# A change to a kernel

A Trainium2 kernel in raw Bass. Each change is traced through the code before it is run; then its result is given, and at the end why.

## The inputs

From the reference program:

~~~python
kernel_name = 'mk_seq_preln_d1_jaxref_r8_f4f777'
_drawn_inputs = setup_inputs
def setup_inputs(seed: int=0):
    np.random.seed(seed)
    _w = jnp.asarray
    def _L0_attn_setup():
        import jax, jax.numpy as jnp
        import numpy as np
        import math
        D = 128
        H = 16
        HEAD_D = D // H
        T = 256
        B = 4
        key = jax.random.key(seed)
        k1, k2, k3 = jax.random.split(key, 3)
        x = jax.random.normal(k1, (B, T, D), dtype=jnp.float32)
        w_attn = jax.random.normal(k2, (D, D + 2 * HEAD_D), dtype=jnp.float32) * (1.0 / math.sqrt(D))
        w_proj = jax.random.normal(k3, (D, D), dtype=jnp.float32) * (1.0 / math.sqrt(D))
        return {'x': x, 'w_attn': w_attn, 'w_proj': w_proj}
    _L0_attn_in = _L0_attn_setup()
    def _L0_ffn_setup():
        import jax, jax.numpy as jnp
        import numpy as np
        DIM = 128
        HEADS = 8
        NUM_EXPERTS = 8192
        NUM_KEYS = 32
        DIM_KEY = 64
        TOPK = 16
        def _rmsnorm(v, g):
            scale = jnp.sqrt(jnp.asarray(v.shape[-1], v.dtype))
            n = jnp.maximum(jnp.linalg.norm(v, axis=-1, keepdims=True), 1e-12)
            return v / n * g * scale
        key = jax.random.key(seed)
        ks = jax.random.split(key, 6)
        B, N = (2, 64)
        x = jax.random.normal(ks[0], (B, N, DIM), dtype=jnp.float32)
        gamma = jnp.ones((DIM,), dtype=jnp.float32)
        wq = jax.random.normal(ks[1], (2 * HEADS * DIM_KEY, DIM), dtype=jnp.float32) * 0.02
        keys = jax.random.normal(ks[2], (HEADS, NUM_KEYS, 2, DIM_KEY), dtype=jnp.float32) * 0.02
        table_down = jax.random.normal(ks[3], (NUM_EXPERTS, DIM), dtype=jnp.float32) * 0.02
        table_up = jax.random.normal(ks[4], (NUM_EXPERTS, DIM), dtype=jnp.float32) * 0.02
        return {'x': x, 'gamma': gamma, 'wq': wq, 'keys': keys, 'table_down': table_down, 'table_up': table_up}
    _L0_ffn_in = _L0_ffn_setup()
    _d = {'L0_attn_x': _L0_attn_in['x'], 'L0_attn_w_attn': _L0_attn_in['w_attn'], 'L0_attn_w_proj': _L0_attn_in['w_proj'], 'L0_ffn_gamma': _L0_ffn_in['gamma'], 'L0_ffn_wq': _L0_ffn_in['wq'], 'L0_ffn_keys': _L0_ffn_in['keys'], 'L0_ffn_table_down': _L0_ffn_in['table_down'], 'L0_ffn_table_up': _L0_ffn_in['table_up']}
    _x0 = _d['L0_attn_x']
    _d['L0_attn_x'] = jax.random.normal(jax.random.fold_in(jax.random.key(seed), 1), (16, 256, 128), dtype=_x0.dtype)
    del _x0
    return _d
def setup_inputs(seed=0):
    import zlib
    import numpy as np
    out = dict(_drawn_inputs(seed))
    spreads = {'L0_ffn_gamma': (1.0, 0.6)}
    factors = {'L0_ffn_wq': 8.0, 'L0_ffn_keys': 8.0, 'L0_ffn_table_down': 8.0, 'L0_ffn_table_up': 8.0}
    for name, (base, spread) in spreads.items():
        noise = np.random.default_rng([zlib.crc32(name.encode()), seed]).standard_normal(out[name].shape)
        drawn = base * np.exp(spread * noise) if base else spread * noise
        out[name] = jnp.asarray(drawn.astype(out[name].dtype))
    for name, factor in factors.items():
        out[name] = (out[name] * factor).astype(out[name].dtype)
    return out
~~~

## The kernel

This version passes the check below. Parts that the changes do not touch are left out, as marked.

~~~python
import concourse.bass as bass
from concourse import mybir
from contextlib import ExitStack
FP32 = mybir.dt.float32
BF16 = mybir.dt.bfloat16
FP16 = mybir.dt.float16
ALU = mybir.AluOpType
ACT = mybir.ActivationFunctionType
AX = mybir.AxisListType
P = 128
BATCHES, T, D = 16, 256, 128
TILES = T // P
H, HD = 16, 8
FH, KEYS, DK = 8, 32, 64
EXPERTS = KEYS * KEYS
CH = EXPERTS // P
TOPK = 16
LISTS = 2 * FH
LN_EPS = 1e-5
MASKED = -float(2 ** 100)
LOWEST = -3.0e38
SIM_PEAK = float(2 ** 15)
Q_PIECE = (0, 0, 0, 1, 1, 2)
K_PIECE = (0, 1, 2, 0, 1, 0)
STACK = len(Q_PIECE) * HD
RANKED = 8
NEAR_BLOCKS = ((0, 2, 1, 7), (2, 2, 1, 4))
FAR_BLOCK = (4, 4, 1, 2)
NEAR = KEYS + sum(na * nb for _, na, _, nb in NEAR_BLOCKS)
PAIRS = NEAR + FAR_BLOCK[1] * FAR_BLOCK[3] + KEYS
RANK_X, RANK_Y = 23, 31
BANK = 512
MAX_STEPS = 12
BUFS = 3
def later(batch):
    return not isinstance(batch, int) or batch > 0
def held(eng, value):
    return value if isinstance(value, int) else eng.to_reg(value)
def build(nc, x, w_attn, w_proj, gamma, wq, keys, down, up, consts, out):
    ctx = ExitStack()
    with ctx:
        def sb(name, shape, dt=FP32):
            return ctx.enter_context(nc.sbuf_tensor(name, shape, dt))
        raised = {}
        def signal(name, per_batch=1):
            sem = ctx.enter_context(nc.semaphore(name))
            raised[sem] = per_batch
            return sem
        def at(sem, batch, n):
            return batch * raised[sem] + n
        def every(sem, batch):
            return at(sem, batch, raised[sem])
        q_scratch = nc.dram_tensor("q_scratch", (P, 3, T), BF16, kind="Internal").ap()
        SEL = P + 2 * BANK + T
# ... lines 55 to 62 left out
        wa = sb("wa", [P, D + 2 * HD])
# ... lines 64 to 71 left out
        rstd1 = sb("rstd1", [P, TILES])
        half_neg = sb("half_neg", [P, TILES])
        ln_tmp = sb("ln_tmp", [P, TILES])
        xhat = sb("xhat", [P, TILES, D])
        xhat_t = sb("xhat_t", [P, T])
        qk_piece = sb("qk_piece", [P, 3, 2 * T], BF16)
        qk_rest = sb("qk_rest", [P, 2 * T])
        v_next = sb("v_next", [P, TILES, HD])
        q_stack = sb("q_stack", [P, H, T], BF16)
        k_stack = sb("k_stack", [P, T], BF16)
        q_ahead = sb("q_ahead", [P, H, T], BF16)
        k_ahead = sb("k_ahead", [P, T], BF16)
        v_blocks = sb("v_blocks", [P, TILES, 4 * (32 + HD)])
# ... lines 85 to 130 left out
        consts_f, wqs, keyt, wkey_sq, all_ones = [
            prob[:, :, :].rearrange("p a b -> p (a b)")[0:rows, end - width:end] for rows, width, end in (
                (P, SEL + EXPERTS, SEL + EXPERTS), (DK, LISTS * D, 6 * EXPERTS), (DK, LISTS * KEYS, 13 * BANK),
                (P, LISTS * KEYS, 14 * BANK), (P, P, 15 * BANK))]
        score = [ctx.enter_context(nc.psum_tensor(f"score{n}", [P, EXPERTS], FP32)) for n in range(BUFS)]
        att = [score[2][:, n * BANK:(n + 1) * BANK] for n in range(2)]
        misc = [ctx.enter_context(nc.psum_tensor(f"misc{n}", [P, BANK], FP32)) for n in range(2)]
# ... lines 138 to 144 left out
        setup_dve = signal("setup_dve")
# ... lines 146 to 153 left out
        xhat_tp = signal("xhat_tp")
        xhat_t_made = signal("xhat_t_made")
        qk_made = signal("qk_made")
        v_made = signal("v_made")
        qk_high = signal("qk_high")
        qk_rest_made = signal("qk_rest_made")
        qk_middle = signal("qk_middle")
        qk_low = signal("qk_low")
        v_next_made = signal("v_next_made")
        scratch_in = signal("scratch_in", 16)
        stack_in = signal("stack_in", 16 * 2 * len(Q_PIECE))
        ahead_in = signal("ahead_in", 16 * 2 * len(Q_PIECE))
        max_scores = signal("max_scores", MAX_STEPS)
# ... lines 167 to 196 left out
        KEY_STEPS = LISTS + FH
        SUM_STEPS = len(NEAR_BLOCKS) + 3
        PAIR_STEPS = SUM_STEPS + 3 * FH
        size_made = signal("size_made")
        cut_made = signal("cut_made")
        key_step = signal("key_step", TILES * KEY_STEPS)
        top_placed = signal("top_placed", 2)
# ... lines 204 to 224 left out
        def schedule(eng, prologue, iteration):
            prologue()
            iteration(0, d=False, f=True, a=True, m=True, p=True)
            with eng.Fori(1, BATCHES - 3) as i:
                iteration(i, d=True, f=True, a=True, m=True, p=True)
            iteration(BATCHES - 3, d=True, f=True, a=True, m=True, p=False)
            iteration(BATCHES - 2, d=True, f=True, a=True, m=False, p=False)
            iteration(BATCHES - 1, d=True, f=True, a=False, m=False, p=False)
            iteration(BATCHES, d=True, f=False, a=False, m=False, p=False)
# ... lines 234 to 314 left out
            def store(b):
                value = held(eng, every(fin_made, b))
                eng.wait_ge(setup_dve, 1)
                eng.wait_ge(fin_made, value)
                eng.dma_start(out_v[b], fin[:, :, :]).then_inc(out_stored, 16)
# ... lines 320 to 344 left out
            def iteration(i, d, f, a, m, p):
                if d and f:
                    age_x2(i - 1)
                if a:
                    load_residual(i + 1)
                if p:
                    load_x(i + 3)
                if f:
                    copy_x2(i)
                if a:
                    keep_xn(i)
                if m:
                    stack_pieces(i + 2)
                    place_max_row(i + 2)
                if p:
                    store_pieces(i + 3)
                    look_ahead(i + 3)
                if d:
                    store(i - 1)
# ... lines 364 to 366 left out
        def _(eng):
            def make_xhat(b):
                eng.wait_ge(ln1_step, every(ln1_step, b))
                if later(b):
                    eng.wait_ge(xhat_made, at(xhat_made, b, 0))
                eng.tensor_tensor(rstd1[:, :], ln_tmp[:, :], half_neg[:, :], ALU.pow).then_inc(rstd1_made, 1)
                if later(b):
                    eng.wait_ge(xhat_tp, at(xhat_tp, b, 0))
                eng.tensor_tensor(xhat[:, :, :], xin[:, :, :], mv1[:, :, 0:1].broadcast_to([P, TILES, D]),
                                  ALU.subtract).then_inc(x_centred, 1)
                eng.wait_ge(rstd1_made, every(rstd1_made, b))
                eng.wait_ge(x_centred, every(x_centred, b))
                eng.tensor_tensor(xhat[:, :, :], xhat[:, :, :], rstd1[:, :].unsqueeze(2).broadcast_to([P, TILES, D]),
                                  ALU.mult).then_inc(xhat_made, 1)
            def qk_low_piece(b):
                eng.wait_ge(qk_middle, every(qk_middle, b))
                if later(b):
                    eng.wait_ge(stack_in, at(stack_in, b, 0))
                    eng.wait_ge(ahead_in, at(ahead_in, b, 0))
                    eng.wait_ge(scratch_in, at(scratch_in, b, 0))
                eng.tensor_tensor(qk_piece[:, 2, :], qk_rest[:, :], qk_piece[:, 1, :],
                                  ALU.subtract).then_inc(qk_low, 1)
            def make_xn(b):
                eng.wait_ge(ln2_step, every(ln2_step, b))
                if later(b):
                    eng.wait_ge(xn_made, at(xn_made, b, 0))
                if later(b):
                    eng.wait_ge(xn_tp, at(xn_tp, b, 0))
                eng.tensor_tensor(scale2[:, :], bounded[:, :], half_neg[:, :], ALU.pow).then_inc(scale2_made, 1)
                value = held(eng, every(scale2_made, b))
                eng.wait_ge(setup_pool, 1)
                eng.wait_ge(scale2_made, value)
                for j in range(TILES):
                    eng.tensor_scalar(xn[:, j, :], x2[:, j, :], mv2[:, j, 0:1], scale2[:, j:j + 1],
                                      ALU.subtract, ALU.mult).then_inc(xn_made, 1)
            def sim_low_piece(b, j):
                eng.wait_ge(sim_high, at(sim_high, b, j + 1))
                if later(b):
                    eng.wait_ge(piece_tp, at(piece_tp, b, 0))
                v = sim[:, j, :].rearrange("p (h k) -> p h k", h=FH)
                eng.tensor_tensor(pieces[:, j, :, 1, :], v, pieces[:, j, :, 0, :],
                                  ALU.subtract).then_inc(sim_low, 1)
            def add_head(b, j, h):
                eng.wait_ge(prob_masked, at(prob_masked, b, j * FH + h + 1))
                if h == 1:
                    if later(b):
                        eng.wait_ge(acc_tp, at(acc_tp, b, 0))
                    so_far = prob[:, j * FH, :]
                else:
                    eng.wait_ge(acc_added, at(acc_added, b, j * (FH - 1) + h - 1))
                    so_far = acc[:, j, :]
                eng.tensor_tensor(acc[:, j, :], so_far, prob[:, j * FH + h, :], ALU.add).then_inc(acc_added, 1)
            def prologue():
# ... lines 420 to 422 left out
                eng.memset(all_ones[:, :], 1.0).then_inc(setup_pool, 1)
                eng.wait_ge(setup_pool, 4)
                eng.memset(one_blocks[:, :].rearrange("p (m w) -> p m w", m=4)[:, :, 0:HD],
                           1.0).then_inc(setup_pool, 1)
                make_xhat(0)
                make_xhat(1)
                qk_low_piece(0)
                qk_low_piece(1)
                make_xhat(2)
                eng.wait_ge(unit_step, 3)
                eng.tensor_tensor(unit_inv[:, :], unit[:, :], half_neg[:, 0:1], ALU.pow).then_inc(unit_step, 1)
                make_xn(0)
                sim_low_piece(0, 0)
                sim_low_piece(0, 1)
                qk_low_piece(2)
            def iteration(i, d, f, a, m, p):
                if a:
                    make_xn(i + 1)
                if p:
                    make_xhat(i + 3)
                if f:
                    add_head(i, 0, 1)
                    add_head(i, 0, 2)
                    add_head(i, 0, 3)
                if p:
                    qk_low_piece(i + 3)
                if f:
                    for h in range(4, FH):
                        add_head(i, 0, h)
                if f and a:
                    for h in range(1, FH):
                        add_head(i, 1, h)
                if a:
                    sim_low_piece(i + 1, 0)
                    sim_low_piece(i + 1, 1)
            schedule(eng, prologue, iteration)
        @block.scalar
        def _(eng):
            def xhat_back(b):
                eng.wait_ge(xhat_tp, every(xhat_tp, b))
                if later(b):
                    eng.wait_ge(v_made, at(v_made, b, 0))
                eng.activation(xhat_t[:, :], misc[1][:, 0:T], ACT.Copy).then_inc(xhat_t_made, 1)
            def qk_high_piece(b):
                eng.wait_ge(qk_made, every(qk_made, b))
                if later(b):
                    eng.wait_ge(stack_in, at(stack_in, b, 0))
                    eng.wait_ge(ahead_in, at(ahead_in, b, 0))
                    eng.wait_ge(scratch_in, at(scratch_in, b, 0))
                eng.activation(qk_piece[:, 0, :], misc[1][:, :], ACT.Copy).then_inc(qk_high, 1)
            def qk_middle_piece(b):
                eng.wait_ge(qk_rest_made, every(qk_rest_made, b))
                eng.activation(qk_piece[:, 1, :], qk_rest[:, :], ACT.Copy).then_inc(qk_middle, 1)
            def v_back(b):
                eng.wait_ge(v_made, every(v_made, b))
                if later(b):
                    eng.wait_ge(v_copied, at(v_copied, b, 0))
                eng.activation(v_next[:, :, :], misc[0][:, 0:TILES * HD].rearrange("p (j e) -> p j e", e=HD),
                               ACT.Copy).then_inc(v_next_made, 1)
            def copy_v(b):
                if later(b):
                    eng.wait_ge(av_made, at(av_made, b, 0))
                else:
                    eng.wait_ge(setup_pool, 5)
                eng.wait_ge(v_next_made, every(v_next_made, b))
                eng.activation(v_blocks[:, :, :].rearrange("p j (m w) -> p j m w", m=4)[:, :, :, 0:HD],
                               v_next[:, :, :].unsqueeze(2).broadcast_to([P, TILES, 4, HD]),
                               ACT.Copy).then_inc(v_copied, 1)
            def max_scores_back(b, u):
                eng.wait_ge(max_scores, at(max_scores, b, u + 1))
                if u == 0 and later(b):
                    eng.wait_ge(max_step, at(max_step, b, 0))
                if u < 4:
                    dst = halves[0][:, 4 * u:4 * u + 4, 0, :]
                    src = att[u % 2][:, :].rearrange("p (h k) -> p h k", h=4)
                else:
                    dst = late_scores[:, 2 * (u - 4):2 * (u - 3), :].rearrange("p h k -> p (h k)")
                    src = att[u % 2][:, :]
                eng.activation(dst, src, ACT.Copy).then_inc(max_kept, 1)
            def max_back(b):
                eng.wait_ge(max_tp, every(max_tp, b))
                if later(b):
                    eng.wait_ge(max_row_in, at(max_row_in, b, 0))
                eng.activation(max_t[:, :], misc[0][0:H * TILES, 0:P], ACT.Copy).then_inc(max_t_made, 1)
            def att_exp(b, u):
                if u == 0 and later(b):
                    eng.wait_ge(av_made, at(av_made, b, 0))
                eng.wait_ge(att_scores, at(att_scores, b, u + 1))
                if u < 8:
                    dst = probs0[:, 2 * u:2 * u + 2, :].rearrange("p h t -> p (h t)")
                else:
                    dst = probs1[:, 4 * (u - 8):4 * (u - 7), :].rearrange("p h t -> p (h t)")
                eng.activation(dst, att[u % 2][:, :], ACT.Exp, scale=float(HD) ** -0.5).then_inc(att_probs, 1)
# ... lines 516 to 561 left out
            def log_sum(b, j):
                eng.wait_ge(total_made, at(total_made, b, j + 1))
                eng.activation(log_total[:, j, :], total[:, j, :], ACT.Ln).then_inc(log_made, 1)
            def pair_probs(b, j, h):
                g = j * FH + h
                if h == 0:
                    eng.wait_ge(lse_step, at(lse_step, b, j + 1))
                eng.wait_ge(scores_made, at(scores_made, b, g + 1))
                if later(b):
                    eng.wait_ge(acc_added, at(acc_added, b - 1, j * (FH - 1) + max(h, 1)))
                elif g == 0:
                    eng.wait_ge(setup_dve, 3)
                    eng.wait_ge(norms_made, 1)
                eng.activation(prob[:, g, :], score[g % BUFS][:, :], ACT.Exp, bias=neg_lse[:, j, h:h + 1],
                               scale=unit[:, :]).then_inc(prob_made, 1)
            def prologue():
                eng.preload_act_table_set("natural_log_exp_and_others")
                xhat_back(0)
                qk_high_piece(0)
                v_back(0)
                copy_v(0)
                qk_middle_piece(0)
                xhat_back(1)
                for u in range(MAX_STEPS):
                    max_scores_back(0, u)
                qk_high_piece(1)
                v_back(1)
                qk_middle_piece(1)
                max_back(0)
                for u in range(MAX_STEPS):
                    att_exp(0, u)
                xhat_back(2)
                invert_sums(0)
                for u in range(MAX_STEPS):
                    max_scores_back(1, u)
# ... lines 597 to 599 left out
                sim_high_piece(0, 0)
                sim_high_piece(0, 1)
                copy_v(1)
                qk_high_piece(2)
                v_back(2)
                qk_middle_piece(2)
                max_back(1)
            def iteration(i, d, f, a, m, p):
                if a:
                    for u in range(MAX_STEPS):
                        att_exp(i + 1, u)
                if d and f:
                    activate(i - 1, 0)
# ... lines 613 to 669 left out
                    qk_middle_piece(i + 3)
                if f:
                    pair_probs(i, 0, 7)
                if m:
                    max_back(i + 2)
                if f:
                    for h in range(FH):
                        pair_probs(i, 1, h)
            schedule(eng, prologue, iteration)
        @block.vector
        def _(eng):
            def ln1(b):
                eng.wait_ge(x_in, every(x_in, b))
                for j in range(TILES):
                    eng.bn_stats(stat1[:, j, :], xin[:, j, :]).then_inc(ln1_step, 1)
                value = held(eng, at(ln1_step, b, TILES))
                if later(b):
                    eng.wait_ge(setup_dve, 1)
                eng.wait_ge(ln1_step, value)
                for j in range(TILES):
                    eng.bn_aggr(mv1[:, j, :], stat1[:, j, :]).then_inc(ln1_step, 1)
                eng.wait_ge(ln1_step, at(ln1_step, b, 2 * TILES))
                if later(b):
                    eng.wait_ge(rstd1_made, at(rstd1_made, b, 0))
                eng.tensor_scalar(ln_tmp[:, :], mv1[:, :, 1], LN_EPS, None, ALU.add).then_inc(ln1_step, 1)
            def qk_remainder(b):
                eng.wait_ge(qk_high, every(qk_high, b))
                eng.wait_ge(qk_made, every(qk_made, b))
                if later(b):
                    eng.wait_ge(qk_low, at(qk_low, b, 0))
                eng.tensor_tensor(qk_rest[:, :], misc[1][:, :], qk_piece[:, 0, :],
                                  ALU.subtract).then_inc(qk_rest_made, 1)
            def fold_max(b, first, last):
                if first == 0:
                    eng.wait_ge(max_kept, every(max_kept, b))
                    eng.tensor_tensor(halves[0][:, :, 1, :], late_scores[:, :, 0:P], late_scores[:, :, P:T],
                                      ALU.max).then_inc(max_step, 1)
                for n in range(max(first, 1), min(last, 5)):
                    eng.wait_ge(max_step, at(max_step, b, n))
                    wide = halves[n - 1][:, :, :, :].rearrange("p h j k -> p (h j) k")
                    half = wide.shape[2] // 2
                    eng.tensor_tensor(halves[n][:, :, :, :].rearrange("p h j k -> p (h j) k"), wide[:, :, 0:half],
                                      wide[:, :, half:2 * half], ALU.max).then_inc(max_step, 1)
                if last < 6:
                    return
                eng.wait_ge(max_step, at(max_step, b, 5))
                if later(b):
                    eng.wait_ge(max_tp, at(max_tp, b, 0))
                eng.tensor_reduce(neg_max[:, :, :], halves[4][:, :, :, :], AX.X, ALU.max,
                                  negate=True).then_inc(max_step, 1)
            def make_y(b):
                eng.wait_ge(av_made, every(av_made, b))
                eng.wait_ge(y_inverse, every(y_inverse, b))
                eng.tensor_tensor(y_t[:, :], misc[0][:, 0:T], y_t[:, :], ALU.mult).then_inc(y_t_made, 1)
            def make_x2(b):
                eng.wait_ge(proj_made, every(proj_made, b))
                eng.wait_ge(xres_in, every(xres_in, b))
                if later(b):
                    eng.wait_ge(x2_copied, at(x2_copied, b, 0))
                if later(b):
                    eng.wait_ge(xn_made, at(xn_made, b, 0))
                eng.tensor_tensor(x2[:, :, :].rearrange("p j d -> p (j d)"),
                                  xres[:, :, :].rearrange("p j d -> p (j d)"),
                                  misc[1][:, 0:TILES * D], ALU.add).then_inc(x2_made, 1)
                eng.wait_ge(x2_made, every(x2_made, b))
                if later(b):
                    eng.wait_ge(scale2_made, at(scale2_made, b, 0))
                for j in range(TILES):
                    eng.bn_stats(stat2[:, j, :], x2[:, j, :]).then_inc(ln2_step, 1)
                value = held(eng, at(ln2_step, b, TILES))
                eng.wait_ge(setup_dve, 1)
                eng.wait_ge(ln2_step, value)
                for j in range(TILES):
                    eng.bn_aggr(mv2[:, j, :], stat2[:, j, :]).then_inc(ln2_step, 1)
                eng.wait_ge(ln2_step, at(ln2_step, b, 2 * TILES))
                eng.tensor_scalar(bounded[:, :], mv2[:, :, 1], LN_EPS, 1e-24 / D, ALU.add,
                                  ALU.mult).then_inc(ln2_step, 1)
                eng.wait_ge(ln2_step, at(ln2_step, b, 2 * TILES + 1))
                eng.tensor_tensor(bounded[:, :], mv2[:, :, 1], bounded[:, :], ALU.max).then_inc(ln2_step, 1)
            def select_keys(b, j):
                n = j * KEY_STEPS
                xs_of = [sim[:, j, 2 * h * KEYS:(2 * h + 1) * KEYS] for h in range(FH)]
                ys_of = [sim[:, j, (2 * h + 1) * KEYS:(2 * h + 2) * KEYS] for h in range(FH)]
                value = held(eng, at(sim_kept, b, j + 1))
                eng.wait_ge(setup_dve, 1)
                eng.wait_ge(sim_kept, value)
                for h in range(FH):
                    eng.max(ranked[:, j, h, RANK_Y:RANK_Y + RANKED], ys_of[h]).then_inc(key_step, 1)
                for h in range(FH):
                    eng.max(ranked[:, j, h, RANK_X:RANK_X + RANKED], xs_of[h]).then_inc(key_step, 1)
                value = held(eng, at(key_step, b, n + FH))
                eng.wait_ge(setup_dve, 1)
                eng.wait_ge(key_step, value)
                for h in range(FH):
                    eng.match_replace(left[:, j, h, :], ranked[:, j, h, RANK_Y:RANK_Y + RANKED], ys_of[h],
                                      LOWEST).then_inc(key_step, 1)
            def sum_pairs(b, j):
                eng.wait_ge(key_step, at(key_step, b, (j + 1) * KEY_STEPS))
                tops = ranked[:, j, :, RANK_X:RANK_Y + RANKED]
                tops_x = tops[:, :, 0:RANKED]
                placed = misc[1][:, 0:FH * 2 * RANKED].rearrange("p (h k) -> p h k", k=2 * RANKED)
                eng.tensor_copy(placed, tops).then_inc(top_placed, 1)
                eng.wait_ge(top_placed, at(top_placed, b, j + 1))
                tops = placed
                first_x, tops_y = tops[:, :, 0:1], tops[:, :, RANKED:2 * RANKED]
                xs = sim[:, j, :].rearrange("p (h a k) -> p h a k", a=2, k=KEYS)[:, :, 0, :]
                eng.tensor_tensor(near[:, :, 0:KEYS], xs, tops_y[:, :, 0:1].broadcast_to([P, FH, KEYS]),
# ... lines 777 to 820 left out
            def bound_sizes(b):
                ends = ranked[:, :, :, TOPK - 1:RANK_Y + RANKED:RANKED]
                eng.tensor_reduce(size[:, :, :], ends, AX.X, ALU.add,
                                  apply_absolute_value=True).then_inc(size_made, 1)
# ... lines 825 to 830 left out
            def sum_best(b, j):
                eng.wait_ge(exps_made, at(exps_made, b, j + 1))
                eng.tensor_reduce(total[:, j, :], exps[:, j, :, :], AX.X, ALU.add).then_inc(total_made, 1)
# ... lines 834 to 839 left out
            def mask(b, j, h):
                g = j * FH + h
                if g == 0:
                    eng.wait_ge(cut_made, every(cut_made, b))
                eng.wait_ge(prob_made, at(prob_made, b, g + 1))
                eng.scalar_tensor_tensor(prob[:, g, :], score[g % BUFS][:, :], cut[:, j, h:h + 1], prob[:, g, :],
                                         ALU.is_ge, ALU.mult).then_inc(prob_masked, 1)
# ... lines 847 to 863 left out
            def finish(b):
# ... lines 865 to 873 left out
                eng.tensor_tensor(fin[:, :, :].rearrange("p j d -> p (j d)"),
                                  residual[:, :, :].rearrange("p j d -> p (j d)"),
                                  misc[1][:, 0:TILES * D], ALU.add).then_inc(fin_made, 1)
            def prologue():
                for stack in (k_ahead, k_stack):
                    eng.memset(stack[:, :], 0.0).then_inc(stack_cleared, 1)
                for stack in (q_ahead, q_stack):
                    eng.memset(stack[:, :, :].rearrange("p h t -> p (h t)"), 0.0).then_inc(stack_cleared, 1)
                ln1(0)
                eng.wait_ge(consts_in, 16)
                eng.tensor_copy(cb[:, :], consts_f[:, 0:SEL]).then_inc(setup_dve, 1)
                eng.tensor_copy(ident_h[:, :], consts_f[:, 0:P]).then_inc(setup_dve, 1)
                eng.tensor_copy(sel[:, :], consts_f[:, SEL:SEL + EXPERTS]).then_inc(setup_dve, 1)
                qk_remainder(0)
                ln1(1)
                qk_remainder(1)
                fold_max(0, 0, 6)
                ln1(2)
                eng.wait_ge(wkey_made, 1)
                eng.tensor_scalar(wkey[:, :], score[0][:, BANK:2 * BANK], gam[:, 0:1], None,
                                  ALU.mult).then_inc(wkey_read, 1)
                eng.wait_ge(wkey_read, 1)
                eng.tensor_tensor(wkey_sq[:, :], wkey[:, :], wkey[:, :], ALU.mult).then_inc(unit_step, 1)
                eng.wait_ge(weights_in, 6 * 16)
                eng.tensor_scalar(wdt[:, :], wdt[:, :], gam[:, 0:1], None, ALU.mult).then_inc(setup_done, 1)
                eng.wait_ge(norms_made, 1)
                eng.tensor_reduce(unit[:, :], score[0][:, 0:BANK], AX.X, ALU.max).then_inc(unit_step, 1)
                eng.wait_ge(unit_step, 2)
                eng.tensor_scalar(unit[:, :], unit[:, :], 1e-30, D / SIM_PEAK ** 2, ALU.max,
                                  ALU.mult).then_inc(unit_step, 1)
                eng.wait_ge(unit_step, 4)
                eng.tensor_scalar(wkey[:, :], wkey[:, :], unit_inv[:, :], None, ALU.mult).then_inc(setup_done, 1)
                eng.reciprocal(unit[:, :], unit_inv[:, :]).then_inc(unit_step, 1)
                eng.wait_ge(unit_step, 5)
                eng.tensor_scalar(neg_unit[:, :], unit[:, :], -1.0, None, ALU.mult).then_inc(unit_step, 1)
                make_y(0)
                make_x2(0)
                fold_max(1, 0, 6)
                qk_remainder(2)
            def iteration(i, d, f, a, m, p):
                if f:
                    select_keys(i, 0)
                    select_keys(i, 1)
                    sum_pairs(i, 0)
                    select_pairs(i, 0)
# ... lines 919 to 950 left out
                    log_sum_exp(i, 1)
                    mask(i, 0, 1)
                    mask(i, 0, 2)
                    mask(i, 0, 3)
                    mask(i, 0, 4)
                    mask(i, 0, 5)
                if p:
                    qk_remainder(i + 3)
                if f:
                    mask(i, 0, 6)
                    mask(i, 0, 7)
                    mask(i, 1, 0)
                    if not a:
                        mask(i, 1, 1)
# ... lines 965 to 975 left out
        def _(eng):
            def fold_keys():
                eng.wait_ge(weights_in, 6 * 16)
                for l in range(LISTS):
                    ins = eng.matmul(score[0][:, BANK + l * KEYS:BANK + (l + 1) * KEYS], wqs[:, l * D:(l + 1) * D],
                                     keyt[:, l * KEYS:(l + 1) * KEYS], start=True, stop=True)
                ins.then_inc(wkey_made, 1)
            def two_transposes(bank, src, sig):
                for j in range(TILES):
                    ins = eng.transpose(bank[:, j * P:(j + 1) * P], src[:, j, :], ident[:, :])
                ins.then_inc(sig, 1)
            def xhat_transpose(b, reader, of_batch):
                eng.wait_ge(xhat_made, every(xhat_made, b))
                eng.wait_ge(reader, every(reader, of_batch))
                two_transposes(misc[1], xhat, xhat_tp)
            def project_qkv(b, reader, of_batch):
                eng.wait_ge(xhat_t_made, every(xhat_t_made, b))
                eng.wait_ge(reader, every(reader, of_batch))
                eng.matmul(misc[1][:, 0:T], wa[:, 0:D], xhat_t[:, :], start=True, stop=True)
                eng.matmul(misc[1][:, T:2 * T], wa[:, 2 * HD:D + 2 * HD], xhat_t[:, :],
                           start=True, stop=True).then_inc(qk_made, 1)
                for j in range(TILES):
                    ins = eng.matmul(misc[0][:, j * HD:(j + 1) * HD], xhat_t[:, j * P:(j + 1) * P],
                                     wa[:, D + HD:D + 2 * HD], start=True, stop=True)
                ins.then_inc(v_made, 1)
            def scores_for_max(b, u):
                if u == 0:
                    if later(b):
                        eng.wait_ge(att_probs, at(att_probs, b, 0))
                    eng.wait_ge(ahead_in, every(ahead_in, b))
                elif u > 1:
                    eng.wait_ge(max_kept, at(max_kept, b, u - 1))
                bank = att[u % 2]
                nh, nk, h0, j = (4, P, 4 * u, 0) if u < 4 else (2, T, 2 * (u - 4), 1)
                for n in range(nh):
                    eng.matmul(bank[:, n * nk:(n + 1) * nk], q_ahead[:, h0 + n, j * P:(j + 1) * P],
                               k_ahead[:, 0:nk], start=n == 0, stop=False)
                late = bank[:, :].rearrange("p (n k) -> p n k", k=nk)[:, :, nk - P:nk]
                ins = eng.matmul(late, ident_bf, mask_q[:, 0:nh, :], start=False, stop=True)
                ins.then_inc(max_scores, 1)
            def max_transpose(b, reader, of_batch):
                eng.wait_ge(max_step, every(max_step, b))
                eng.wait_ge(reader, every(reader, of_batch))
                eng.transpose(misc[0][0:H * TILES, 0:P], neg_max[:, :, :].rearrange("p h j -> p (h j)"),
                              ident[:, :]).then_inc(max_tp, 1)
            def scores_for_probs(b, u):
                if u == 0:
                    eng.wait_ge(stack_in, every(stack_in, b))
                    eng.wait_ge(max_row_in, every(max_row_in, b))
                    if not later(b):
                        eng.wait_ge(ones_in, 16)
                    if isinstance(b, int) and b < 2:
                        eng.wait_ge(max_kept, every(max_kept, b))
                    else:
                        eng.wait_ge(prob_masked, at(prob_masked, b - 2, TILES * FH - 1))
                elif u > 1:
                    eng.wait_ge(att_probs, at(att_probs, b, u - 1))
                bank = att[u % 2]
                if u < 8:
                    nq, k, q = T, k_stack[:, 0:P], q_stack[:, 2 * u:2 * u + 2, :]
                else:
                    nq, k, q = P, k_stack[:, P:T], q_stack[:, 4 * (u - 8):4 * (u - 7), P:T]
                eng.matmul(bank[:, :], k, q, start=True, stop=False)
                early = bank[:, :].rearrange("p (n t) -> p n t", t=nq)[:, :, 0:P]
                eng.matmul(early, ident_bf, mask_t[:, 0:BANK // nq, :], start=False, stop=True).then_inc(att_scores, 1)
            def weigh_values(b, j, reader, of_batch):
                if j == 0:
                    eng.wait_ge(v_copied, every(v_copied, b))
                    eng.wait_ge(reader, every(reader, of_batch))
                    eng.wait_ge(att_probs, at(att_probs, b, 8))
                else:
                    eng.wait_ge(att_probs, every(att_probs, b))
                for m in range(4):
                    for n in range(2):
                        for g in range(4):
                            block = (one_blocks[:, :] if n else v_blocks[:, j, :])[:, 32 * m:32 * m + 32]
                            rows = misc[0][32 * g:32 * g + 32, n * T:(n + 1) * T]
                            if j == 0:
                                eng.matmul(rows, block, probs0[:, 4 * g + m, :], start=m + n == 0, stop=False)
                            else:
                                ins = eng.matmul(rows[:, P:T], block, probs1[:, 4 * g + m, :], start=False,
                                                 stop=m + n == 4)
                if j == 1:
                    ins.then_inc(av_made, 1)
# ... lines 1060 to 1066 left out
            def xn_transpose(b, reader, of_batch):
                eng.wait_ge(xn_made, every(xn_made, b))
                eng.wait_ge(reader, every(reader, of_batch))
                two_transposes(misc[0], xn, xn_tp)
            def key_scores(b, j, reader, of_batch):
                eng.wait_ge(reader, every(reader, of_batch))
                eng.wait_ge(xn_t_made, every(xn_t_made, b))
                eng.matmul(misc[1 - j][:, :], xn_t[:, j * P:(j + 1) * P], wkey[:, :],
                           start=True, stop=True).then_inc(sim_made, 1)
# ... lines 1076 to 1096 left out
            def pair_scores(b, j, h, a, m):
                g = j * FH + h
                if h == 0:
                    eng.wait_ge(piece_t_made, at(piece_t_made, b, j + 1))
                if g < 2 and not a:
                    eng.wait_ge(act_made, at(act_made, b, g + 1))
                elif g < 2:
                    if later(b):
                        eng.wait_ge(gated, at(gated, b - 1, g + 1))
                elif g == 2 and m:
                    eng.wait_ge(max_kept, every(max_kept, b + 2))
                elif g == 2 and a:
                    eng.wait_ge(att_probs, every(att_probs, b + 1))
                elif g == 2:
                    eng.wait_ge(prob_masked, at(prob_masked, b - 1, TILES * FH - 1))
                else:
                    eng.wait_ge(prob_masked, at(prob_masked, b, g - 2))
                for half in range(2):
                    cols = slice(half * BANK, (half + 1) * BANK)
                    ins = eng.matmul(score[g % BUFS][:, cols], pieces_t[:, j, h, :], sel[:, cols],
                                     start=True, stop=True)
                ins.then_inc(scores_made, 1)
            def acc_transposes(b, j):
# ... lines 1120 to 1127 left out
                ins.then_inc(acc_tp, 1)
            def expert_output(b, j, chunks, reader, of_batch):
                if j == 0 and chunks[0] == 0:
                    eng.wait_ge(reader, every(reader, of_batch))
                eng.wait_ge(gated, at(gated, b, j + 1))
                for c in chunks:
                    ins = eng.matmul(misc[1][:, j * D:(j + 1) * D], gated_t[:, c, j * P:(j + 1) * P],
                                     wu[:, c, :], start=c == 0, stop=c == CH - 1)
                if chunks[-1] == CH - 1:
                    ins.then_inc(down_made, 1)
            def keep_busy(bank, count):
                for _ in range(count):
                    eng.matmul(bank[:, 0:T], ident_h[:, :], sel[:, 0:T], start=True, stop=True)
            def prologue():
                eng.wait_ge(ident_in, 16)
                xhat_transpose(0, setup_pool, 0)
                eng.wait_ge(wa_in, 16)
                project_qkv(0, xhat_t_made, 0)
                xhat_transpose(1, qk_rest_made, 0)
                eng.wait_ge(setup_dve, 3)
                keep_busy(score[1], 40)
                for u in range(MAX_STEPS):
                    scores_for_max(0, u)
                project_qkv(1, xhat_t_made, 1)
                fold_keys()
                max_transpose(0, v_next_made, 1)
                keep_busy(score[1], 16)
                eng.wait_ge(unit_step, 1)
                eng.matmul(score[0][:, 0:BANK], all_ones[:, :], wkey_sq[:, :], start=True,
                           stop=True).then_inc(norms_made, 1)
                for u in range(MAX_STEPS):
                    scores_for_probs(0, u)
                xhat_transpose(2, qk_rest_made, 1)
                weigh_values(0, 0, max_t_made, 0)
                weigh_values(0, 1, max_t_made, 0)
                for u in range(4):
                    scores_for_max(1, u)
                project_y(0, xhat_t_made, 2)
                eng.wait_ge(setup_done, 2)
                for u in range(4, MAX_STEPS):
                    scores_for_max(1, u)
                xn_transpose(0, y_t_made, 0)
                key_scores(0, 0, x2_made, 0)
                key_scores(0, 1, xn_t_made, 0)
                eng.wait_ge(sim_kept, every(sim_kept, 0))
                project_qkv(2, v_copied, 1)
                max_transpose(1, v_next_made, 2)
            def iteration(i, d, f, a, m, p):
                if a:
                    eng.wait_ge(max_t_made, every(max_t_made, i + 1))
                if a and d:
                    hidden_units(i - 1, 1, range(0, 4), xn_kept)
                for u in range(MAX_STEPS):
# ... lines 1181 to 1240 left out
                    pair_scores(i, 0, 3, a, m)
                if p:
                    project_qkv(i + 3, sim_kept, i + 1)
                if f:
                    pair_scores(i, 0, 4, a, m)
                    pair_scores(i, 0, 5, a, m)
                    pair_scores(i, 0, 6, a, m)
                if p:
                    eng.wait_ge(v_next_made, every(v_next_made, i + 3))
                    keep_busy(misc[0], 2)
                if f:
                    pair_scores(i, 0, 7, a, m)
                if p:
                    keep_busy(misc[0], 2)
                if m:
                    if p:
                        max_transpose(i + 2, v_next_made, i + 3)
                    else:
                        max_transpose(i + 2, sim_kept, i + 1)
                if d:
                    if p:
                        reader, of_batch = qk_rest_made, i + 3
                    elif a:
                        reader, of_batch = sim_kept, i + 1
                    elif f:
                        reader, of_batch = piece_t_made, i
                    else:
                        reader, of_batch = fin_made, i - 2
                for n in range(4):
                    if f:
                        pair_scores(i, 1, n, a, m)
                    if d:
                        expert_output(i - 1, n // 2, range(4 * (n % 2), 4 * (n % 2) + 4), reader, of_batch)
                if m:
                    eng.wait_ge(max_t_made, every(max_t_made, i + 2))
                if f:
                    for h in range(4, FH):
                        pair_scores(i, 1, h, a, m)
# ... lines 1279 to 1281 left out
def constants():
# ... lines 1283 to 1286 left out
    masks = [np.tile(tri, (1, 4)), np.tile(tri.T, (1, 4))]
# ... lines 1288 to 1291 left out
def kernel(L0_attn_x, L0_attn_w_attn, L0_attn_w_proj, L0_ffn_gamma, L0_ffn_wq, L0_ffn_keys,
# ... lines 1293 to 1309 left out
    args = [nc.dram_tensor(n, a.shape, mybir.dt.from_np(a.dtype), kind="ExternalInput").ap()
            for n, a in arrays.items()]
    out = nc.dram_tensor("out", (BATCHES, T, D), FP32, kind="ExternalOutput").ap()
# ... lines 1313 to 1316 left out
~~~

## The check

Each version is built for the chip and then run in the instruction-level simulator with its race detector on. The run must end, and the outputs must be finite and agree with the reference within bounds. A version can fail by a data race, a semaphore race, a deadlock, NaN or inf, wrong values, a read of memory that it has not written, or a refusal by the build. The simulator fills memory that was never written with NaN and refuses most reads of bytes that still belong to an earlier tile.

## Change 1, to the kernel above

~~~diff
--- before.py
+++ after.py
@@ -75,7 +75,7 @@
         xhat = sb("xhat", [P, TILES, D])
         xhat_t = sb("xhat_t", [P, T])
         qk_piece = sb("qk_piece", [P, 3, 2 * T], BF16)
-        qk_rest = sb("qk_rest", [P, 2 * T])
+        neg_ident_bf = sb("neg_ident_bf", [P, P], BF16)
         v_next = sb("v_next", [P, TILES, HD])
         q_stack = sb("q_stack", [P, H, T], BF16)
         k_stack = sb("k_stack", [P, T], BF16)
@@ -157,6 +157,7 @@
         v_made = signal("v_made")
         qk_high = signal("qk_high")
         qk_rest_made = signal("qk_rest_made")
+        qk_last_made = signal("qk_last_made")
         qk_middle = signal("qk_middle")
         qk_low = signal("qk_low")
         v_next_made = signal("v_next_made")
@@ -378,14 +379,6 @@
                 eng.wait_ge(x_centred, every(x_centred, b))
                 eng.tensor_tensor(xhat[:, :, :], xhat[:, :, :], rstd1[:, :].unsqueeze(2).broadcast_to([P, TILES, D]),
                                   ALU.mult).then_inc(xhat_made, 1)
-            def qk_low_piece(b):
-                eng.wait_ge(qk_middle, every(qk_middle, b))
-                if later(b):
-                    eng.wait_ge(stack_in, at(stack_in, b, 0))
-                    eng.wait_ge(ahead_in, at(ahead_in, b, 0))
-                    eng.wait_ge(scratch_in, at(scratch_in, b, 0))
-                eng.tensor_tensor(qk_piece[:, 2, :], qk_rest[:, :], qk_piece[:, 1, :],
-                                  ALU.subtract).then_inc(qk_low, 1)
             def make_xn(b):
                 eng.wait_ge(ln2_step, every(ln2_step, b))
                 if later(b):
@@ -426,15 +419,12 @@
                            1.0).then_inc(setup_pool, 1)
                 make_xhat(0)
                 make_xhat(1)
-                qk_low_piece(0)
-                qk_low_piece(1)
                 make_xhat(2)
                 eng.wait_ge(unit_step, 3)
                 eng.tensor_tensor(unit_inv[:, :], unit[:, :], half_neg[:, 0:1], ALU.pow).then_inc(unit_step, 1)
                 make_xn(0)
                 sim_low_piece(0, 0)
                 sim_low_piece(0, 1)
-                qk_low_piece(2)
             def iteration(i, d, f, a, m, p):
                 if a:
                     make_xn(i + 1)
@@ -444,8 +434,6 @@
                     add_head(i, 0, 1)
                     add_head(i, 0, 2)
                     add_head(i, 0, 3)
-                if p:
-                    qk_low_piece(i + 3)
                 if f:
                     for h in range(4, FH):
                         add_head(i, 0, h)
@@ -472,7 +460,10 @@
                 eng.activation(qk_piece[:, 0, :], misc[1][:, :], ACT.Copy).then_inc(qk_high, 1)
             def qk_middle_piece(b):
                 eng.wait_ge(qk_rest_made, every(qk_rest_made, b))
-                eng.activation(qk_piece[:, 1, :], qk_rest[:, :], ACT.Copy).then_inc(qk_middle, 1)
+                eng.activation(qk_piece[:, 1, :], misc[1][:, :], ACT.Copy).then_inc(qk_middle, 1)
+            def qk_low_piece(b):
+                eng.wait_ge(qk_last_made, every(qk_last_made, b))
+                eng.activation(qk_piece[:, 2, :], misc[1][:, :], ACT.Copy).then_inc(qk_low, 1)
             def v_back(b):
                 eng.wait_ge(v_made, every(v_made, b))
                 if later(b):
@@ -581,12 +572,14 @@
                 v_back(0)
                 copy_v(0)
                 qk_middle_piece(0)
+                qk_low_piece(0)
                 xhat_back(1)
                 for u in range(MAX_STEPS):
                     max_scores_back(0, u)
                 qk_high_piece(1)
                 v_back(1)
                 qk_middle_piece(1)
+                qk_low_piece(1)
                 max_back(0)
                 for u in range(MAX_STEPS):
                     att_exp(0, u)
@@ -603,6 +596,7 @@
                 qk_high_piece(2)
                 v_back(2)
                 qk_middle_piece(2)
+                qk_low_piece(2)
                 max_back(1)
             def iteration(i, d, f, a, m, p):
                 if a:
@@ -673,7 +667,11 @@
                 if m:
                     max_back(i + 2)
                 if f:
-                    for h in range(FH):
+                    pair_probs(i, 1, 0)
+                if p:
+                    qk_low_piece(i + 3)
+                if f:
+                    for h in range(1, FH):
                         pair_probs(i, 1, h)
             schedule(eng, prologue, iteration)
         @block.vector
@@ -692,13 +690,6 @@
                 if later(b):
                     eng.wait_ge(rstd1_made, at(rstd1_made, b, 0))
                 eng.tensor_scalar(ln_tmp[:, :], mv1[:, :, 1], LN_EPS, None, ALU.add).then_inc(ln1_step, 1)
-            def qk_remainder(b):
-                eng.wait_ge(qk_high, every(qk_high, b))
-                eng.wait_ge(qk_made, every(qk_made, b))
-                if later(b):
-                    eng.wait_ge(qk_low, at(qk_low, b, 0))
-                eng.tensor_tensor(qk_rest[:, :], misc[1][:, :], qk_piece[:, 0, :],
-                                  ALU.subtract).then_inc(qk_rest_made, 1)
             def fold_max(b, first, last):
                 if first == 0:
                     eng.wait_ge(max_kept, every(max_kept, b))
@@ -884,9 +875,8 @@
                 eng.tensor_copy(cb[:, :], consts_f[:, 0:SEL]).then_inc(setup_dve, 1)
                 eng.tensor_copy(ident_h[:, :], consts_f[:, 0:P]).then_inc(setup_dve, 1)
                 eng.tensor_copy(sel[:, :], consts_f[:, SEL:SEL + EXPERTS]).then_inc(setup_dve, 1)
-                qk_remainder(0)
+                eng.tensor_scalar(neg_ident_bf[:, :], consts_f[:, 0:P], -1.0, None, ALU.mult).then_inc(setup_dve, 1)
                 ln1(1)
-                qk_remainder(1)
                 fold_max(0, 0, 6)
                 ln1(2)
                 eng.wait_ge(wkey_made, 1)
@@ -909,7 +899,6 @@
                 make_y(0)
                 make_x2(0)
                 fold_max(1, 0, 6)
-                qk_remainder(2)
             def iteration(i, d, f, a, m, p):
                 if f:
                     select_keys(i, 0)
@@ -954,8 +943,6 @@
                     mask(i, 0, 3)
                     mask(i, 0, 4)
                     mask(i, 0, 5)
-                if p:
-                    qk_remainder(i + 3)
                 if f:
                     mask(i, 0, 6)
                     mask(i, 0, 7)
@@ -998,6 +985,14 @@
                     ins = eng.matmul(misc[0][:, j * HD:(j + 1) * HD], xhat_t[:, j * P:(j + 1) * P],
                                      wa[:, D + HD:D + 2 * HD], start=True, stop=True)
                 ins.then_inc(v_made, 1)
+            def take_piece(b, n):
+                if n == 0:
+                    eng.wait_ge(setup_dve, 4)
+                    eng.wait_ge(qk_high, every(qk_high, b))
+                else:
+                    eng.wait_ge(qk_middle, every(qk_middle, b))
+                eng.matmul(misc[1][:, :], neg_ident_bf[:, :], qk_piece[:, n, :], start=False,
+                           stop=True, skip_group_check=True).then_inc(qk_last_made if n else qk_rest_made, 1)
             def scores_for_max(b, u):
                 if u == 0:
                     if later(b):
@@ -1143,13 +1138,16 @@
                 xhat_transpose(0, setup_pool, 0)
                 eng.wait_ge(wa_in, 16)
                 project_qkv(0, xhat_t_made, 0)
-                xhat_transpose(1, qk_rest_made, 0)
-                eng.wait_ge(setup_dve, 3)
+                take_piece(0, 0)
+                take_piece(0, 1)
+                xhat_transpose(1, qk_low, 0)
                 keep_busy(score[1], 40)
                 for u in range(MAX_STEPS):
                     scores_for_max(0, u)
                 project_qkv(1, xhat_t_made, 1)
+                take_piece(1, 0)
                 fold_keys()
+                take_piece(1, 1)
                 max_transpose(0, v_next_made, 1)
                 keep_busy(score[1], 16)
                 eng.wait_ge(unit_step, 1)
@@ -1157,7 +1155,7 @@
                            stop=True).then_inc(norms_made, 1)
                 for u in range(MAX_STEPS):
                     scores_for_probs(0, u)
-                xhat_transpose(2, qk_rest_made, 1)
+                xhat_transpose(2, qk_low, 1)
                 weigh_values(0, 0, max_t_made, 0)
                 weigh_values(0, 1, max_t_made, 0)
                 for u in range(4):
@@ -1171,6 +1169,8 @@
                 key_scores(0, 1, xn_t_made, 0)
                 eng.wait_ge(sim_kept, every(sim_kept, 0))
                 project_qkv(2, v_copied, 1)
+                take_piece(2, 0)
+                take_piece(2, 1)
                 max_transpose(1, v_next_made, 2)
             def iteration(i, d, f, a, m, p):
                 if a:
@@ -1244,6 +1244,8 @@
                 if f:
                     pair_scores(i, 0, 4, a, m)
                     pair_scores(i, 0, 5, a, m)
+                if p:
+                    take_piece(i + 3, 0)
                     pair_scores(i, 0, 6, a, m)
                 if p:
                     eng.wait_ge(v_next_made, every(v_next_made, i + 3))
@@ -1259,7 +1261,7 @@
                         max_transpose(i + 2, sim_kept, i + 1)
                 if d:
                     if p:
-                        reader, of_batch = qk_rest_made, i + 3
+                        reader, of_batch = qk_low, i + 3
                     elif a:
                         reader, of_batch = sim_kept, i + 1
                     elif f:
@@ -1269,6 +1271,8 @@
                 for n in range(4):
                     if f:
                         pair_scores(i, 1, n, a, m)
+                    if n == 0 and p:
+                        take_piece(i + 3, 1)
                     if d:
                         expert_output(i - 1, n // 2, range(4 * (n % 2), 4 * (n % 2) + 4), reader, of_batch)
                 if m:
~~~

### Trace

1. The hunks in order.
 - `qk_rest` (fp32, 2048 bytes a partition) goes; `neg_ident_bf` (bf16, 256 bytes) comes.
 - Semaphore `qk_last_made` is added, one a batch.
 - Pool: `qk_low_piece` and its four calls go.
 - Scalar: `qk_middle_piece` reads `misc[1]`; a new `qk_low_piece` reads `misc[1]` after `qk_last_made`; it is called for batches 0, 1, 2 in the prologue and after `pair_probs(i, 1, 0)` in the iteration.
 - Vector: `qk_remainder` and its four calls go; a fourth `setup_dve` increment writes `neg_ident_bf`.
 - Tensor: `take_piece` adds minus a piece onto `misc[1]`; prologue calls for 0, 1, 2; readers become `qk_low`; the wait for `setup_dve` 3 goes.
 - Tensor iteration: `take_piece(i + 3, 0)` lands before `pair_scores(i, 0, 6, a, m)`, `take_piece(i + 3, 1)` after `pair_scores(i, 1, 0)`.

2. New name `neg_ident_bf`: Vector writes it from `consts_f[:, 0:P]`, fourth increment of `setup_dve`. `take_piece(b, 0)` has `eng.wait_ge(setup_dve, 4)`, and n = 1 follows it on TensorE. The operands are SBUF bf16 with a 512-column fp32 output, one bank. Legal.

3. `consts_f` aliases `prob`. Can `pair_probs(0, 0, 0)`, which waits only for `setup_dve` 3, overwrite it before the fourth read? It also waits for `norms_made`; that matmul follows `take_piece(0, 0)` on TensorE and waits for `unit_step` 1, raised by Vector after the read. Ordered. The removed wait for 3 before `keep_busy(score[1], 40)` is covered by the wait for 4.

4. `qk_piece` reuse. TensorE now reads pieces 0 and 1. Scalar passed `qk_rest_made` and `qk_last_made` of batch b-1 before writing batch b, so both reads are finished. The DMA waits for `stack_in`, `ahead_in` and `scratch_in` remain in `qk_high_piece`, and the other two pieces are written later on Scalar. Sound.

5. Accumulation bits. `project_qkv` runs `misc[1][:, 0:T]` with `start=True`, then `misc[1][:, T:2 * T]` with `start=True`. The Trainium skill (PSUM) says a starting matmul clears the written-bits of the whole 2 KiB bank in the quadrants it writes. Columns 0:256 are therefore left with clear bits and 256:512 with set bits. `take_piece(b, 0)` with `start=False` overwrites columns 0:256 with -high and subtracts properly only in 256:512. The q middle piece becomes -high, and the second take yields about 0: q pieces sum to nothing. These are wrong values, finite, seen only if the run reaches the comparison.

6. Prologue waits. TensorE `take_piece(0, 0)` needs `qk_high` 1; Scalar does `qk_high_piece(0)` early. Scalar `qk_middle_piece(0)` needs `take_piece(0, 0)`, then `qk_low_piece(0)` needs `take_piece(0, 1)`, then `xhat_transpose(1, qk_low, 0)` proceeds. For batch 1, `qk_middle_piece(1)` comes after `max_scores_back(0, ...)`, whose producers are already issued. No cycle among these.

7. The removed `qk_remainder(b)` waited on Vector for `qk_high` and `qk_made`. Did anything on Vector rely on that? Vector also writes `misc[1]`: in `sum_pairs`, `placed = misc[1][:, 0:FH * 2 * RANKED]` is columns 0:128, written by `eng.tensor_copy(placed, tops)`.
 Before the change Vector ran `fold_max(1, 0, 6)`, `qk_remainder(2)`, `select_keys(0, 0)`, `select_keys(0, 1)`, `sum_pairs(0, 0)`. The remainder was the last reader of `misc[1]` for batch 2, on the same engine.
 After the change Vector runs `fold_max(1, 0, 6)` and goes straight to `select_keys(0, 0)`, whose wait is `sim_kept` for batch 0. Ahead of its copy, `sum_pairs(0, 0)` waits only for `key_step` 24, raised by Vector itself.

8. The other side for batch 2. TensorE prologue: `eng.wait_ge(sim_kept, every(sim_kept, 0))`, then `project_qkv(2, v_copied, 1)` writes all of `misc[1]`, then `take_piece(2, 0)` and `take_piece(2, 1)` write it again. Scalar reads it in `qk_high_piece(2)`, `qk_middle_piece(2)`, `qk_low_piece(2)`. All this starts from the same `sim_kept` value that releases Vector.
 Could TensorE wait for Vector's copy? `project_qkv(2, ...)` waits for `xhat_t_made` and `v_copied`; `take_piece` waits for `qk_high` and `qk_middle`. None is `top_placed`. Could Vector wait for them? `select_keys` waits for `sim_kept`, `setup_dve` 1 and its own `key_step`; `fold_max(1)` waits for `max_kept` of batch 1, raised by Scalar before `qk_high_piece(2)`. None is `qk_low` or `qk_last_made`. Both directions are open: Vector's write to columns 0:128 of `misc[1]` is unordered with TensorE's writes and Scalar's reads. The same bank and quadrants are involved too, which the Trainium skill calls a collision.

9. Does the same hole exist in the steady state? There Vector's `mask(i, 1, 1)` needs `prob_made` for g = 9, which Scalar raises after `qk_low_piece(i + 3)`; the following `sum_pairs(i + 1, 0)` comes after that mask. Ordered. The hole is the prologue one, for batch 2.

10. Iteration nesting on TensorE. After the hunk, `pair_scores(i, 0, 6, a, m)` stands under `if p:`. Trips 0 to 12 have p true and keep it. Trips 13, 14, 15 have f true, p false, and skip g = 6. `scores_made` loses one increment in each, so it can reach 253 by the end of batch 15's scores. `pair_probs(15, 1, 5)` is g = 13 and waits for 15*16 + 14 = 254 (16 a batch, as its `at` numbering and 16 calls imply). It never arrives. Scalar hangs there at the latest; the lines holding `acc_transposes` in the iteration are left out, so an earlier stop in trip 14 cannot be settled from print.
 In trip 13, Scalar's g = 6 is released by g = 7's scores and reads the old g = 3 contents of `score[0]`, which are wrong values but ordered.

11. `expert_output` with p: `qk_low(i + 3)` needs `take_piece(i + 3, 1)`, issued just before it, and Scalar's `pair_probs(i, 1, 0)`, whose scores are already issued. No cycle there.

12. Weighing. Three faults: the unordered `misc[1]` accesses around batch 2, met at the start of trip 0; the hang from three missing score increments, met in trips 14 or 15; and q pieces overwritten instead of accumulated, visible only in final values. The first is met far earlier than the hang, and the race detector looks for exactly that. The forecast is a data race on `misc[1]`, with the hang as the next most likely report.

Verdict before the run: it fails with a data race (chance of passing: 1 in 100).

### Result

The version failed with a data race.

~~~text
PsumBankConflict: PSUM bank conflict (core 0): DVE WRITE(misc1) and the earlier PE WRITE(misc1) both use PSUM bank 7, partitions 0-31, and nothing orders them: the earlier instruction is PE instruction #280 and engine DVE is only synchronized with PE instructions through #274.
Prior Instruction I-3495 :  PE Matmult wait:S[qk_middle]>=3 out=[dt.float32@misc1_set:[[512, 128], [1, 512]]] in=[dt.bfloat16@qk_piece_set+512:[[1536, 128], [1, 512]], dt.bfloat16@neg_ident_bf_set:[[128, 128], [1, 128]]] start_tensor_calc=False stop_tensor_calc=True tile_size=(128, 128) tile_position=(0, 0)  update:S[qk_last_made]++1
Current Instruction I-1869 : DVE TensorCopy wait:S[key_step]>=24 out=[dt.float32@misc1_set:[[512, 128], [1, 128]]] in=[dt.float32@ranked_set+23:[[640, 128], [40, 8], [1, 16]]]  update:S[top_placed]++1
~~~

## Trying a fix

Steps 7 and 8 found it: PE #280 is `take_piece(2, 1)`, and DVE, synchronized through #274, is at `sum_pairs(0, 0)`. Vector needs an order after batch 2's last `misc[1]` access: `qk_low`. Steps 5 and 10 name faults hidden behind it, mended too.

~~~diff
--- before.py
+++ after.py
@@ -900,4 +900,5 @@
                 make_x2(0)
                 fold_max(1, 0, 6)
+                eng.wait_ge(qk_low, every(qk_low, 2))
             def iteration(i, d, f, a, m, p):
                 if f:
@@ -979,7 +980,7 @@
                 eng.wait_ge(xhat_t_made, every(xhat_t_made, b))
                 eng.wait_ge(reader, every(reader, of_batch))
-                eng.matmul(misc[1][:, 0:T], wa[:, 0:D], xhat_t[:, :], start=True, stop=True)
+                eng.matmul(misc[1][:, 0:T], wa[:, 0:D], xhat_t[:, :], start=True, stop=False)
                 eng.matmul(misc[1][:, T:2 * T], wa[:, 2 * HD:D + 2 * HD], xhat_t[:, :],
-                           start=True, stop=True).then_inc(qk_made, 1)
+                           start=False, stop=True).then_inc(qk_made, 1)
                 for j in range(TILES):
                     ins = eng.matmul(misc[0][:, j * HD:(j + 1) * HD], xhat_t[:, j * P:(j + 1) * P],
@@ -1245,8 +1246,7 @@
                     pair_scores(i, 0, 4, a, m)
                     pair_scores(i, 0, 5, a, m)
+                    pair_scores(i, 0, 6, a, m)
                 if p:
                     take_piece(i + 3, 0)
-                    pair_scores(i, 0, 6, a, m)
-                if p:
                     eng.wait_ge(v_next_made, every(v_next_made, i + 3))
                     keep_busy(misc[0], 2)
~~~

`qk_low` 3 follows both takes and Scalar's last read, and nothing before it needs Vector past `fold_max(1, 0, 6)`. One start for the bank leaves every column's bit set, so both takes accumulate. `pair_scores(i, 0, 6, a, m)` runs under `f` again, restoring 16 score increments a batch; the take follows it, ahead of `qk_middle_piece` and `pair_probs(i, 0, 7)`. The left-out iteration lines could still hold a wait cycle or a lost ordering. Chance of passing: 82 in 100.

The patched version passed the check.

The run confirms the three hunks together; none was tested alone, and the patched version was not run on a chip. The patch cures the race and keeps the takes on TensorE. `eng.wait_ge(qk_low, every(qk_low, 2))` stands before `select_keys(0, 0)`, though only `sum_pairs(0, 0)` needs it, so both selections give up overlap with batch 2's takes. The forecast's "nothing before it needs Vector past `fold_max(1, 0, 6)`" partly rests on left-out lines.

## Why change 1 failed

Before the change, `qk_remainder(2)` protected the copy: it waited on Vector for `qk_made` and `qk_high`, and so ordered batch 2's projection and Scalar's read ahead of it. The deciding rule is the message's unordered same-bank access, and the Trainium skill (PSUM) agrees: two engines on one bank and quadrant at once raise an error on trn2. If they overlap on a chip, the run completes with an error status and the Vector write may be dropped.

The trace in hindsight. Steps 7 and 8 decided it.

Step 10 is false in "it can reach 253": the count cannot pass 244, though `pair_probs(15, 1, 5)` holds as a latest bound for the hang. Trip 15 starts with at most 238 increments. `pair_probs(15, 0, 4)` needs 245, the trip's seventh, from g = 7, whose scores wait for the mask of g = 4. That closes a cycle earlier. Scalar already depends on the next trip at `pair_probs(13, 1, 7)`: it waits for 224 and batch 13 brings the count only to 223. Whether trip 14's first score can still come rests on left-out lines; if it cannot, Scalar stops in trip 13, before the trips that step 12 names.

Step 9 rests on left-out lines: with p true, a is true, so the printed `mask(i, 1, 1)` does not run.

The failing run settles the race only. It stopped before the trips of the hang and before any comparison of values, so neither the hang nor the cleared written-bits of step 5 were shown; the patched version has neither.

To carry over. When a block is deleted from one engine's stream, list the waits it carried and check each later access of that engine that relied on them, in SBUF or in PSUM. Check the prologue as well, where steady-state waits may not yet help.
